# A change to a kernel

A Trainium2 kernel in raw Bass for eight cores. Each change is traced through the code before it is run; then its result is given, and at the end why.

## The inputs

From the reference program:

~~~python
kernel_name = 'mk_dlrm_tower_d1_rec_r8_1a91f6'
~~~

The reference program's inputs, by name, type and shape, before any split over the cores:

~~~text
dense_ctx: float32 [2048, 16]
ids: int32 [2048, 32]
tbl_0: float32 [1000, 256]
tbl_1: float32 [12500, 256]
tbl_2: float32 [1250, 256]
tbl_3: float32 [12500, 256]
tbl_4: float32 [1000, 256]
tbl_5: float32 [1000, 256]
tbl_6: float32 [1000, 256]
tbl_7: float32 [1000, 256]
tbl_8: float32 [12500, 256]
tbl_9: float32 [1250, 256]
tbl_10: float32 [1000, 256]
tbl_11: float32 [1250, 256]
tbl_12: float32 [1000, 256]
tbl_13: float32 [1250, 256]
tbl_14: float32 [1250, 256]
tbl_15: float32 [12500, 256]
tbl_16: float32 [1250, 256]
tbl_17: float32 [12500, 256]
tbl_18: float32 [1250, 256]
tbl_19: float32 [1250, 256]
tbl_20: float32 [12500, 256]
tbl_21: float32 [1000, 256]
tbl_22: float32 [12500, 256]
tbl_23: float32 [12500, 256]
tbl_24: float32 [1250, 256]
tbl_25: float32 [1000, 256]
tbl_26: float32 [1250, 256]
tbl_27: float32 [1250, 256]
tbl_28: float32 [1250, 256]
tbl_29: float32 [1000, 256]
tbl_30: float32 [1000, 256]
tbl_31: float32 [1000, 256]
W_top1: float32 [512, 512]
b_top1: float32 [512]
W_top2: float32 [512, 256]
b_top2: float32 [256]
W_top3: float32 [256, 1]
~~~

## The kernel

This version passes the check below.

~~~python
from contextlib import ExitStack
import concourse.bass as bass
from concourse import mybir
from concourse.alu_op_type import AluOpType as ALU
NCORES = 8
P = 128
NFIELD = 32
NDIM = 256
NCHUNK = NDIM // P
NDENSE = 16
NSLOT = P // NFIELD
NPAIR = NFIELD * (NFIELD - 1) // 2
NCLASS = 2
NROW = NFIELD // NCLASS
SKEW = NFIELD + NCLASS
RUN = SKEW // 2
NPICK = P
SIZES = (16, 16, 16, 8, 8)
PARTS = ((0, 1), (2,), (3,), (4,))
PAIR = 2 * NFIELD
UNIT = 2
SINGLES = 2
ROUND = 4
RING = 16
AHEAD = 4
LOAD_BEHIND = (1, 4)
NHID = (4, 512, 256)
BATCH_BEFORE_DOTS = {"pick": 2}
BATCH_AFTER_DOTS = {"turn": 0, "features": 4}
LATE_BATCH_BEFORE_DOTS = {"pick": 2, "features": 7}
LATE_BATCH_AFTER_DOTS = {"turn": 0}
PART_BEFORE_DOTS = {"score": 12}
PART_AFTER_DOTS = {"layer1a": 4, "layer1b": 6, "flip": 8, "layer2": 10, "layer3": 14}
TILED_BEFORE_DOTS = {"score": 10}
TILED_AFTER_DOTS = {"layer1a": 4, "layer1b": 4, "flip": 6, "layer2": 8, "layer3": 12}
def pair_rows():
    rows = []
    for start in range(0, (NPAIR + NDENSE) // NCLASS, NPICK):
        for a in range(NCLASS):
            for feature in range(start, start + NPICK):
                n, k = divmod(feature, RUN)
                row, field = divmod(SKEW * n + k + 1, NFIELD)
                i, j = sorted((NCLASS * row + a, field))
                rows.append(NPAIR + n if i == j else i * (NFIELD - 1) - i * (i - 1) // 2 + j - i - 1)
    return rows
def batches():
    return [(sum(SIZES[:b]), n) for b, n in enumerate(SIZES)]
def part_ranges():
    starts = [first for first, n in batches()]
    return [(starts[p[0]], sum(SIZES[b] for b in p)) for p in PARTS]
def plan(ngroup):
    sizes = [UNIT] * ((ngroup - SINGLES) // UNIT) + [1] * SINGLES
    units = [(sum(sizes[:u]), n) for u, n in enumerate(sizes)]
    rounds = [(first, ROUND) for first in range(0, ngroup - ROUND, ROUND)] + [(ngroup - ROUND, ROUND - 1), (ngroup - 1, 1)]
    ends = [first + n for first, n in batches()]
    part_ends = [first + n for first, n in part_ranges()]
    last, last_part = len(ends) - 1, len(part_ends) - 1
    def stages_at(unit, of_batch, of_late_batch, of_part, of_tiled_part):
        first, n = unit
        at = [(stage, b) for b in range(last)
              for stage, after in (of_batch if b < last - 1 else of_late_batch).items()
              if first < ends[b] + after <= first + n]
        at += [(stage, p) for p in range(last_part - 1)
               for stage, after in (of_part if len(PARTS[p]) > 1 else of_tiled_part).items()
               if first < part_ends[p] + after <= first + n]
        return at
    stages = []
    for u, unit in enumerate(units):
        stages.append(("rows", u))
        stages += stages_at(unit, BATCH_BEFORE_DOTS, LATE_BATCH_BEFORE_DOTS, PART_BEFORE_DOTS,
                            TILED_BEFORE_DOTS)
        stages += [("dots", w) for w in (u - 1, u) if w >= 0 and (sum(units[w]) in ends) == (w == u)]
        stages += stages_at(unit, BATCH_AFTER_DOTS, LATE_BATCH_AFTER_DOTS, PART_AFTER_DOTS,
                            TILED_AFTER_DOTS)
    stages.append(("finish", last_part))
    return units, rounds, stages
def dlrm_tower(nc, early, table, consts, out):
    fp32 = mybir.dt.float32
    int32 = mybir.dt.int32
    uint32 = mybir.dt.uint32
    ACT = mybir.ActivationFunctionType
    ngroup = early.shape[1] - P - 1
    units, rounds, stages = plan(ngroup)
    batch = batches()
    nbatch, nunit = len(batch), len(units)
    last = nbatch - 1
    K1, nhid1, nhid2 = NHID
    M1 = nhid1 // P
    NHALF = K1 // NCLASS
    assert NHALF == 2 and NROW == NDENSE
    part = part_ranges()
    npart = len(part)
    last_part = npart - 1
    part_of = {b: p for p, of in enumerate(PARTS) for b in of}
    samples = [n * NSLOT for first, n in part]
    tiles = [P // n for n in samples]
    outs1 = [nhid1 // t for t in tiles]
    outs2 = [nhid2 // t for t in tiles]
    assert all(n * t == P for n, t in zip(samples, tiles))
    NXP = 2
    HALF_ROWS = NROW // NHALF
    unit_of_end = {first + n: u for u, (first, n) in enumerate(units)}
    round_ending = {unit_of_end[first + n]: r for r, (first, n) in enumerate(rounds)}
    round_of = {g: r for r, (first, n) in enumerate(rounds) for g in range(first, first + n)}
    batch_of = {g: b for b, (first, n) in enumerate(batch) for g in range(first, first + n)}
    ctx = ExitStack()
    with ctx:
        def sb(name, shape, dt=fp32):
            return ctx.enter_context(nc.sbuf_tensor(name, shape, dt))
        def pb(name, shape):
            return ctx.enter_context(nc.psum_tensor(name, shape, fp32))
        def sem(name):
            return ctx.enter_context(nc.semaphore(name))
        early_sb = sb("early_sb", [P, ngroup + 1 + P], int32)
        places_sb = early_sb[:, 0:ngroup + 1]
        ident = early_sb[:, ngroup + 1:].bitcast(fp32)
        row_of = sb("row_of", [P, ngroup], int32)
        rows = sb("rows", [P, ngroup, NDIM])
        rows_t = sb("rows_t", [P, RING, NCHUNK, P])
        dots = [sb(f"dots{b}", [P, NROW, NFIELD]) for b in range(nbatch)]
        square = [sb(f"square{b}", [P, 1 + NROW * SKEW]) for b in range(nbatch)]
        feat = sb("feat", [P, nbatch, NROW * RUN])
        consts_sb = sb("consts_sb", list(consts.shape))
        ncap = 1 + nbatch * NROW
        small_sizes = sorted({n for n in samples if n < P})
        widths = [ncap, M1, nhid2, nhid2, K1 * nhid1, M1 * nhid2]
        for n in small_sizes:
            widths += [nhid1 * n // P, nhid2 * n // P, nhid2 * n // P, n]
        starts = [sum(widths[:i]) for i in range(len(widths) + 1)]
        fields = [consts_sb[:, left:right] for left, right in zip(starts, starts[1:])]
        cap_dense, bias1_t, bias2, weight3, w1_flat, w2_flat = fields[0:6]
        small_parts = {n: fields[6 + 4 * i:10 + 4 * i] for i, n in enumerate(small_sizes)}
        w1_sb = w1_flat.rearrange("p (k n) -> p k n", n=nhid1)
        w2_sb = w2_flat.rearrange("p (k n) -> p k n", n=nhid2)
        feat_t = sb("feat_t", [P, K1, ngroup * NSLOT])
        sum1 = [sb(f"sum1_{p}", [P, outs1[p]]) for p in range(npart)]
        hid1 = [sb(f"hid1_{p}", [P, outs1[p]]) for p in range(npart)]
        weighed = [sb(f"weighed{p}", [P, outs2[p]]) for p in range(npart)]
        part_score = sb("part_score", [P, npart])
        y_row = sb("y_row", [1, ngroup * NSLOT])
        xp = [pb(f"xp{i}", [P, UNIT, NCHUNK, P]) for i in range(NXP)]
        gp = [pb(f"gp{i}", [P, ROUND * P]) for i in range(2)]
        mlp = [pb(f"mlp{i}", [P, nhid1]) for i in range(4)]
        early_loaded = sem("early_loaded")
        consts_loaded = sem("consts_loaded")
        row_of_ready = sem("row_of_ready")
        gathered = [sem(f"gathered{u}") for u in range(nunit)]
        transposed = sem("transposed")
        rows_t_act = sem("rows_t_act")
        rows_t_dve = sem("rows_t_dve")
        multiplied = sem("multiplied")
        dots_act = sem("dots_act")
        dots_dve = sem("dots_dve")
        turned = sem("turned")
        feat_ready = sem("feat_ready")
        first_ready = sem("first_ready")
        feat_transposed = sem("feat_transposed")
        feat_t_ready = sem("feat_t_ready")
        layer1_done = sem("layer1_done")
        sum1_ready = sem("sum1_ready")
        flipped = sem("flipped")
        hid1_ready = sem("hid1_ready")
        layer2_done = sem("layer2_done")
        part_score_ready = sem("part_score_ready")
        layer3_done = sem("layer3_done")
        y_ready = sem("y_ready")
        y_stored = sem("y_stored")
        def features_psum(b, h):
            return (xp[0][:, 0, 0, :], mlp[3][:, 0:P])[h] if b == last else mlp[1 + 2 * h][:, 0:P]
        def layer1_psum(p):
            return gp[0][:, 0:outs1[p]] if p == last_part else mlp[0][:, 0:outs1[p]]
        def flip_psum(p):
            return xp[0][:, 0, 0, 0:outs1[p]] if p == last_part else mlp[1][:, 0:outs1[p]]
        def layer2_psum(p):
            return xp[1][:, 0, 0, 0:outs2[p]] if p == last_part else mlp[2][:, 0:outs2[p]]
        def layer3_psum(p):
            return gp[1][0:1, 0:samples[p]] if p == last_part else mlp[3][0:1, 0:samples[p]]
        def sample_range(first, n):
            return slice(first * NSLOT, (first + n) * NSLOT)
        def rows_t_taken(engine, u):
            if u % 2 == 0:
                engine.wait_ge(rows_t_act, u // 2 + 1)
            else:
                engine.wait_ge(rows_t_dve, u // 2 + 1)
        def rows_t_at(u):
            first, n = units[u]
            return rows_t[:, first % RING:first % RING + n, :, :]
        def round_dots(r, slot):
            q = slice(NFIELD * slot, NFIELD * (slot + 1))
            first, n = rounds[r]
            b = batch_of[first]
            start = first - batch[b][0]
            block = gp[r % 2][q, 0:n * P].rearrange("p (g f) -> p g f", f=P)[:, :, q]
            return dots[b][q, start:start + n, :], block
        def rounds_upto(b):
            return sum(batch_of[first] <= b for first, n in rounds)
        def y_place(p):
            return y_row[0:1, sample_range(*part[p])]
        block = ctx.enter_context(nc.Block())
        @block.sync
        def _(sp):
            sp.dma_start(early_sb[:, :], early).then_inc(early_loaded, 16)
            sp.wait_ge(y_ready, npart)
            sp.dma_start(out.rearrange("b w -> w b"), y_row[:, :]).then_inc(y_stored, 16)
            sp.wait_ge(y_stored, 16)
        @block.gpsimd
        def _(pool):
            pool.wait_ge(row_of_ready, 1)
            for u, (first, n) in enumerate(units):
                if u >= AHEAD:
                    pool.wait_ge(transposed, u - AHEAD + 1)
                for g in range(first, first + n):
                    pool.indirect_dma_start(
                        out=rows[:, g, :], out_offset=None, in_=table[:, :],
                        in_offset=bass.IndirectOffsetOnAxis(ap=row_of[:, g:g + 1].bitcast(uint32), axis=0),
                    ).then_inc(gathered[u], 16)
                if u in LOAD_BEHIND:
                    size = P // len(LOAD_BEHIND)
                    piece = slice(LOAD_BEHIND.index(u) * size, (LOAD_BEHIND.index(u) + 1) * size)
                    pool.dma_start(consts_sb[piece, :], consts[piece, :], single_packet=True).then_inc(consts_loaded, 16)
        @block.tensor
        def _(pe):
            def transpose_rows(u):
                first, n = units[u]
                pe.wait_ge(gathered[u], 16 * n)
                if u >= NXP:
                    rows_t_taken(pe, u - NXP)
                for h in range(n):
                    for c in range(NCHUNK):
                        done = nc.tensor.transpose(xp[u % NXP][:, h, c, :], rows[:, first + h, c * P:(c + 1) * P],
                                                   ident[:, :])
                done.then_inc(transposed, 1)
            def multiply_rows(u):
                first, n = units[u]
                rows_t_taken(pe, u)
                r = round_of[first]
                start = rounds[r][0]
                if first == start and r >= 2:
                    pe.wait_ge(dots_act, r - 1)
                    pe.wait_ge(dots_dve, r - 1)
                for g in range(first, first + n):
                    step = PAIR if batch_of[g] == last else P
                    for c in range(NCHUNK):
                        for q in range(0, P, step):
                            x = rows_t[:, g % RING, c, q:q + step]
                            at = (g - start) * P + q
                            done = nc.tensor.matmul(gp[r % 2][q:q + step, at:at + step], x, x,
                                                    start=(c == 0), stop=(c == NCHUNK - 1))
                if u in round_ending:
                    done.then_inc(multiplied, 1)
            def transpose_features(b, h):
                pe.wait_ge(feat_ready, b * NHALF + h + 1)
                pe.wait_ge(first_ready, b * NHALF + h + 1)
                if h == 0 and b > 0:
                    pe.wait_ge(feat_t_ready, b * NHALF)
                if h == 0 and b < last and part_of[b] > 0:
                    pe.wait_ge(y_ready, part_of[b])
                nc.tensor.transpose(features_psum(b, h), feat[:, b, h * NPICK:(h + 1) * NPICK],
                                    ident[:, :]).then_inc(feat_transposed, 1)
            def layer1_chunk(p, k):
                if k % NCLASS == 0:
                    pe.wait_ge(feat_t_ready, PARTS[p][-1] * NHALF + k // NCLASS + 1)
                n = samples[p]
                for j in range(tiles[p]):
                    done = nc.tensor.matmul(layer1_psum(p)[j * n:(j + 1) * n, :], feat_t[:, k, sample_range(*part[p])],
                                            w1_sb[:, k, j * outs1[p]:(j + 1) * outs1[p]],
                                            start=(k == 0), stop=(k == K1 - 1))
                if k == K1 - 1:
                    done.then_inc(layer1_done, 1)
            def flip(p):
                pe.wait_ge(sum1_ready, p + 1)
                for c in range(outs1[p] // P):
                    at = slice(c * P, (c + 1) * P)
                    done = nc.tensor.transpose(flip_psum(p)[:, at], sum1[p][:, at], ident[:, :])
                done.then_inc(flipped, 1)
            def layer2_bias(p):
                n = samples[p]
                for j in range(tiles[p]):
                    q = j * n
                    nc.tensor.matmul(layer2_psum(p)[q:q + n, :], ident[:, q:q + 1].broadcast_to([P, n]),
                                     bias2 if n == P else small_parts[n][1], start=True, stop=False)
            def layer2_chunks(p, chunks):
                n = samples[p]
                if 0 in chunks:
                    pe.wait_ge(hid1_ready, p + 1)
                for k in chunks:
                    had, c = divmod(k, M1 // tiles[p])
                    for j in range(tiles[p]):
                        done = nc.tensor.matmul(layer2_psum(p)[j * n:(j + 1) * n, :],
                                                hid1[p][:, c * P + had * n:c * P + (had + 1) * n],
                                                w2_sb[:, k, j * outs2[p]:(j + 1) * outs2[p]],
                                                start=False, stop=(k == M1 - 1))
                if M1 - 1 in chunks:
                    done.then_inc(layer2_done, 1)
            def layer3(p):
                pe.wait_ge(part_score_ready, p + 1)
                n = samples[p]
                nc.tensor.matmul(layer3_psum(p), part_score[:, p:p + 1], ident[:, :] if n == P else small_parts[n][3],
                                 start=True, stop=True).then_inc(layer3_done, 1)
            def finish(p):
                before = p - 1
                for k in range(K1):
                    layer1_chunk(before, k)
                for h in range(NHALF):
                    transpose_features(last, h)
                flip(before)
                for k in range(K1):
                    layer1_chunk(p, k)
                layer2_bias(before)
                layer2_chunks(before, range(0, M1 // 2))
                flip(p)
                layer2_bias(p)
                layer2_chunks(before, range(M1 // 2, M1))
                layer2_chunks(p, range(M1))
                layer3(before)
                layer3(p)
            pe.wait_ge(early_loaded, 16)
            for stage, at in stages:
                if stage == "rows":
                    transpose_rows(at)
                elif stage == "dots":
                    multiply_rows(at)
                elif stage == "features":
                    if at == 0:
                        pe.wait_ge(consts_loaded, 16 * len(LOAD_BEHIND))
                    for h in range(NHALF):
                        transpose_features(at, h)
                elif stage == "layer1a":
                    for k in range(0, K1 // 2):
                        layer1_chunk(at, k)
                elif stage == "layer1b":
                    for k in range(K1 // 2, K1):
                        layer1_chunk(at, k)
                elif stage == "flip":
                    flip(at)
                elif stage == "layer2":
                    layer2_bias(at)
                    layer2_chunks(at, range(M1))
                elif stage == "layer3":
                    layer3(at)
                elif stage == "finish":
                    finish(at)
        @block.scalar
        def _(act):
            def take_rows_t(u):
                if u % 2 == 0:
                    n = units[u][1]
                    act.wait_ge(transposed, u + 1)
                    nc.scalar.copy(rows_t_at(u), xp[u % NXP][:, 0:n, :, :]).then_inc(rows_t_act, 1)
            def take_dots(u):
                if u in round_ending:
                    r = round_ending[u]
                    act.wait_ge(multiplied, r + 1)
                    for slot in (0, 1):
                        done = nc.scalar.copy(*round_dots(r, slot))
                    done.then_inc(dots_act, 1)
            def pick(b):
                skewed = square[b][:, 2:2 + (NROW - 1) * SKEW].rearrange("p (r s) -> p r s", s=SKEW)
                run = feat[:, b, :].rearrange("p (r k) -> p r k", k=RUN)
                for h in range(NHALF):
                    act.wait_ge(turned, b * NHALF + h + 1)
                    r = slice(h * HALF_ROWS, min((h + 1) * HALF_ROWS, NROW - 1))
                    nc.scalar.copy(run[:, r, 1:], skewed[:, r, 0:RUN - 1]).then_inc(feat_ready, 1)
            def take_flip(p):
                act.wait_ge(flipped, p + 1)
                if samples[p] == P:
                    for c in range(M1):
                        at = slice(c * P, (c + 1) * P)
                        done = nc.scalar.activation(hid1[p][:, at], flip_psum(p)[:, at], ACT.Relu,
                                                    bias=bias1_t[:, c:c + 1])
                else:
                    done = nc.scalar.activation(hid1[p][:, :], flip_psum(p), ACT.Relu)
                done.then_inc(hid1_ready, 1)
            def take_layer3(p):
                act.wait_ge(layer3_done, p + 1)
                nc.scalar.copy(y_place(p), layer3_psum(p)).then_inc(y_ready, 1)
            def finish(p):
                pick(last)
                take_flip(p - 1)
                take_flip(p)
                take_layer3(p - 1)
                take_layer3(p)
            for stage, at in stages:
                if stage == "rows":
                    take_rows_t(at)
                elif stage == "dots":
                    take_dots(at)
                elif stage == "pick":
                    pick(at)
                elif stage == "flip":
                    take_flip(at)
                elif stage == "layer3":
                    take_layer3(at)
                elif stage == "finish":
                    finish(at)
        @block.vector
        def _(dve):
            def take_rows_t(u):
                if u % 2 == 1:
                    n = units[u][1]
                    dve.wait_ge(transposed, u + 1)
                    nc.vector.tensor_copy(rows_t_at(u), xp[u % NXP][:, 0:n, :, :]).then_inc(rows_t_dve, 1)
            def take_dots(u):
                if u in round_ending:
                    r = round_ending[u]
                    dve.wait_ge(multiplied, r + 1)
                    for slot in (2, 3):
                        done = nc.vector.tensor_copy(*round_dots(r, slot))
                    done.then_inc(dots_dve, 1)
            def turn(b):
                dve.wait_ge(dots_act, rounds_upto(b))
                dve.wait_ge(dots_dve, rounds_upto(b))
                if b == 0:
                    dve.wait_ge(consts_loaded, 16 * len(LOAD_BEHIND))
                for h in range(NHALF):
                    i = slice(h * NFIELD // NHALF, (h + 1) * NFIELD // NHALF)
                    nc.vector.transpose(
                        square[b][:, i.start * NROW:i.stop * NROW].rearrange("p (i g) -> p i g", g=NROW),
                        dots[b][:, :, i].rearrange("p g i -> p i g")).then_inc(turned, 1)
                skewed = square[b][:, 1:].rearrange("p (r s) -> p r s", s=SKEW)
                run = feat[:, b, :].rearrange("p (r k) -> p r k", k=RUN)
                for h in range(NHALF):
                    dve.wait_ge(turned, b * NHALF + h + 1)
                    r = slice(h * HALF_ROWS, (h + 1) * HALF_ROWS)
                    at = 1 + b * NROW
                    nc.vector.scalar_tensor_tensor(run[:, r, 0], skewed[:, r, 0], cap_dense[:, 0:1],
                                                   cap_dense[:, at + r.start:at + r.stop],
                                                   ALU.min, ALU.add).then_inc(first_ready, 1)
            def take_features(b, h):
                n = batch[b][1]
                dve.wait_ge(feat_transposed, b * NHALF + h + 1)
                mine = feat_t[:, h * NCLASS:(h + 1) * NCLASS, sample_range(*batch[b])]
                every = features_psum(b, h).rearrange("p (s a g) -> p a s g", a=NCLASS, g=NROW)
                nc.vector.tensor_copy(mine.rearrange("p a (s g) -> p a s g", g=n),
                                      every[:, :, :, 0:n]).then_inc(feat_t_ready, 1)
            def take_layer1(p):
                dve.wait_ge(layer1_done, p + 1)
                if samples[p] == P:
                    done = nc.vector.tensor_copy(sum1[p][:, :], layer1_psum(p))
                else:
                    done = nc.vector.tensor_tensor(sum1[p][:, :], layer1_psum(p), small_parts[samples[p]][0], ALU.add)
                done.then_inc(sum1_ready, 1)
            def take_score(p):
                dve.wait_ge(layer2_done, p + 1)
                nc.vector.scalar_tensor_tensor(weighed[p][:, :], layer2_psum(p), 0.0,
                                               weight3 if samples[p] == P else small_parts[samples[p]][2],
                                               ALU.max, ALU.mult,
                                               accum_out=part_score[:, p:p + 1]).then_inc(part_score_ready, 1)
            def finish(p):
                turn(last)
                take_layer1(p - 1)
                for h in range(NHALF):
                    take_features(last, h)
                take_layer1(p)
                take_score(p - 1)
                take_score(p)
            dve.wait_ge(early_loaded, 16)
            nc.vector.tensor_tensor(row_of[:, :], places_sb[:, 0:ngroup],
                                    places_sb[:, ngroup:].broadcast_to([P, ngroup]), ALU.add).then_inc(row_of_ready, 1)
            for b, (first, n) in enumerate(batch):
                if n < NROW:
                    nc.vector.memset(dots[b][:, n:, :], 0.0)
            for stage, at in stages:
                if stage == "rows":
                    take_rows_t(at)
                elif stage == "dots":
                    take_dots(at)
                elif stage == "turn":
                    turn(at)
                elif stage == "features":
                    for h in range(NHALF):
                        take_features(at, h)
                elif stage == "layer1b":
                    take_layer1(at)
                elif stage == "score":
                    take_score(at)
                elif stage == "finish":
                    finish(at)
def kernel(**inputs):
    import numpy as np
    import concourse.bacc as bacc
    from concourse.bass_utils import run_bass_kernel_spmd
    x = {name: np.asarray(a) for name, a in inputs.items()}
    tables = [x[f"tbl_{n}"] for n in range(NFIELD)]
    samples = x["ids"].shape[0] // NCORES
    groups = batches()
    starts = np.cumsum([0] + [t.shape[0] for t in tables[:-1]]).astype(np.int32)
    def by_partition(a):
        return np.ascontiguousarray(a.reshape(-1, P, a.shape[1]).transpose(1, 0, 2))
    b1, b2, w3 = x["b_top1"], x["b_top2"], x["W_top3"]
    small = [b1.reshape(-1, P).T, np.tile(b2.reshape(1, -1), (P, 1)), np.tile(w3.reshape(1, -1), (P, 1))]
    tiled = []
    for s in sorted({n * NSLOT for first, n in part_ranges() if n * NSLOT < P}):
        tiles = P // s
        tiled += [np.repeat(a.reshape(tiles, -1), s, axis=0) for a in (b1, b2, w3)]
        tiled.append(np.tile(np.eye(s, dtype=np.float32), (tiles, 1)))
    table = np.concatenate(tables, axis=0)
    shared = [np.concatenate(small, axis=1).astype(np.float32)]
    shared += [by_partition(a).reshape(P, -1) for a in (x["W_top1"][pair_rows()], x["W_top2"])]
    eye = np.eye(P, dtype=np.float32).view(np.int32)
    in_maps = []
    for c in range(NCORES):
        ids, dense = [], np.zeros((NSLOT, NCLASS, NROW, 1 + len(groups) * NDENSE), np.float32)
        dense[:, 0, :, 0] = np.finfo(np.float32).max
        for b, (first, n) in enumerate(groups):
            own = slice(c * samples + first * NSLOT, c * samples + (first + n) * NSLOT)
            ids.append(x["ids"][own].reshape(NSLOT, n, NFIELD).transpose(0, 2, 1).reshape(P, n))
            dense[:, 1, 0:n, 1 + b * NDENSE:1 + (b + 1) * NDENSE] = x["dense_ctx"][own].reshape(NSLOT, n, NDENSE)
        places = np.concatenate(ids + [np.tile(starts, NSLOT)[:, None]], axis=1)
        in_maps.append({"early": np.concatenate([places, eye], axis=1), "table": table,
                        "consts": np.concatenate([dense.reshape(P, -1), *shared, *tiled], axis=1)})
    nc = bacc.Bacc("TRN2", target_bir_lowering=False, num_devices=NCORES)
    aps = {name: nc.dram_tensor(name, a.shape, mybir.dt.from_np(a.dtype), kind="ExternalInput").ap()
           for name, a in in_maps[0].items()}
    out = nc.dram_tensor("y", (samples, 1), mybir.dt.float32, kind="ExternalOutput").ap()
    dlrm_tower(nc, aps["early"], aps["table"], aps["consts"], out)
    r = run_bass_kernel_spmd(nc, in_maps, core_ids=list(range(NCORES)))
    return np.concatenate([r.results[c]["y"] for c in range(NCORES)], axis=0)
~~~

## The check

Each version is built for the chip and then run in the instruction-level simulator with its race detector on. The run must end, and the outputs must be finite and agree with the reference within bounds. A version can fail by a data race, a semaphore race, a deadlock, NaN or inf, wrong values, a read of memory that it has not written, or a refusal by the build. The simulator fills memory that was never written with NaN and refuses most reads of bytes that still belong to an earlier tile.

## Change 1, to the kernel above

~~~diff
--- before.py
+++ after.py
@@ -20,7 +20,7 @@
 PAIR = 2 * NFIELD
 UNIT = 2
 SINGLES = 2
-ROUND = 4
+ROUND = 8
 RING = 16
 AHEAD = 4
 LOAD_BEHIND = (1, 4)
@@ -51,7 +51,8 @@
 def plan(ngroup):
     sizes = [UNIT] * ((ngroup - SINGLES) // UNIT) + [1] * SINGLES
     units = [(sum(sizes[:u]), n) for u, n in enumerate(sizes)]
-    rounds = [(first, ROUND) for first in range(0, ngroup - ROUND, ROUND)] + [(ngroup - ROUND, ROUND - 1), (ngroup - 1, 1)]
+    rounds = [(first, ROUND) for first in range(0, ngroup - ROUND, ROUND)]
+    rounds += [(ngroup - 8, 4), (ngroup - 4, 3), (ngroup - 1, 1)]
     ends = [first + n for first, n in batches()]
     part_ends = [first + n for first, n in part_ranges()]
     last, last_part = len(ends) - 1, len(part_ends) - 1
@@ -140,7 +141,7 @@
         y_row = sb("y_row", [1, ngroup * NSLOT])
         xp = [pb(f"xp{i}", [P, UNIT, NCHUNK, P]) for i in range(NXP)]
         gp = [pb(f"gp{i}", [P, ROUND * P]) for i in range(2)]
-        mlp = [pb(f"mlp{i}", [P, nhid1]) for i in range(4)]
+        mlp = [pb(f"mlp{i}", [P, nhid1]) for i in range(2)]
         early_loaded = sem("early_loaded")
         consts_loaded = sem("consts_loaded")
         row_of_ready = sem("row_of_ready")
@@ -166,15 +167,15 @@
         y_ready = sem("y_ready")
         y_stored = sem("y_stored")
         def features_psum(b, h):
-            return (xp[0][:, 0, 0, :], mlp[3][:, 0:P])[h] if b == last else mlp[1 + 2 * h][:, 0:P]
+            return xp[0][:, 0, 0, :] if b == last and h == 0 else mlp[1][:, h * P:(h + 1) * P]
         def layer1_psum(p):
             return gp[0][:, 0:outs1[p]] if p == last_part else mlp[0][:, 0:outs1[p]]
         def flip_psum(p):
-            return xp[0][:, 0, 0, 0:outs1[p]] if p == last_part else mlp[1][:, 0:outs1[p]]
+            return xp[0][:, 0, 0, 0:outs1[p]] if p == last_part else mlp[0][:, 0:outs1[p]]
         def layer2_psum(p):
-            return xp[1][:, 0, 0, 0:outs2[p]] if p == last_part else mlp[2][:, 0:outs2[p]]
+            return xp[1][:, 0, 0, 0:outs2[p]] if p == last_part else mlp[1][:, NHALF * P:NHALF * P + outs2[p]]
         def layer3_psum(p):
-            return gp[1][0:1, 0:samples[p]] if p == last_part else mlp[3][0:1, 0:samples[p]]
+            return gp[1][0:1, 0:samples[p]] if p == last_part else mlp[0][0:1, 0:samples[p]]
         def sample_range(first, n):
             return slice(first * NSLOT, (first + n) * NSLOT)
         def rows_t_taken(engine, u):
@@ -253,13 +254,13 @@
                 pe.wait_ge(first_ready, b * NHALF + h + 1)
                 if h == 0 and b > 0:
                     pe.wait_ge(feat_t_ready, b * NHALF)
-                if h == 0 and b < last and part_of[b] > 0:
-                    pe.wait_ge(y_ready, part_of[b])
                 nc.tensor.transpose(features_psum(b, h), feat[:, b, h * NPICK:(h + 1) * NPICK],
                                     ident[:, :]).then_inc(feat_transposed, 1)
             def layer1_chunk(p, k):
                 if k % NCLASS == 0:
                     pe.wait_ge(feat_t_ready, PARTS[p][-1] * NHALF + k // NCLASS + 1)
+                if k == 0 and 0 < p < last_part:
+                    pe.wait_ge(y_ready, p)
                 n = samples[p]
                 for j in range(tiles[p]):
                     done = nc.tensor.matmul(layer1_psum(p)[j * n:(j + 1) * n, :], feat_t[:, k, sample_range(*part[p])],
~~~

### Trace

1. The diff, in order.
 - `ROUND = 8`: the width of `gp` and the number of groups per round.
 - `plan`: a new `rounds` list with a tail of 4, 3 and 1.
 - `mlp`: 2 tensors instead of 4.
 - `features_psum`: both halves in `mlp[1]` at columns `h*P`, except the last batch's half 0 in `xp[0]`.
 - `flip_psum`: `mlp[1]` becomes `mlp[0]`. `layer2_psum`: `mlp[2]` becomes `mlp[1]` from column 256. `layer3_psum`: `mlp[3]` becomes `mlp[0]`.
 - `transpose_features`: the `y_ready` wait is removed.
 - `layer1_chunk`: gains `if k == 0 and 0 < p < last_part: pe.wait_ge(y_ready, p)`.

2. Rounds. `ngroup` is 16+16+16+8+8 = 64. `range(0, 56, 8)` gives firsts 0, 8, ..., 48, then (56,4), (60,3), (63,1): 10 rounds covering 64 groups. Units are 31 pairs and 2 singles with ends 2, 4, ..., 62, 63, 64, so every round end (8, ..., 56, 60, 63, 64) is a unit end. No round crosses a batch: batch 3 is 48..55, and batch 4 is rounds 7, 8 and 9. `rounds_upto` gives 2, 4, 6, 7, 10. The counts agree.

3. PSUM space. `gp` is 1024 fp32 = 4 KiB = 2 banks each, 4 in all. `xp` is 2*2*128 = 512 fp32 = 1 bank each, 2 in all. `mlp` is 512 fp32, 1 bank each, 2 in all. That makes 8 banks, exactly the capacity.

4. Does a matmul into `gp` cross a bank? `at = (g - start) * P + q` with width 128 or 64: group 3 ends at column 512 and group 4 starts at 512. No crossing. Each pair of `c` for one block runs with no other start on that bank and quadrant between them (the last batch's two steps lie in different quadrants), so accumulation holds.

5. Does a round overwrite `gp` before it is taken? Round r at its first unit waits `dots_act >= r - 1` and `dots_dve >= r - 1`, which means round r-2 has been copied. Round 2 waits for 1, round 9 waits for 8. `round_dots` reads `n*P` = 1024 columns over two banks; the Trainium skill (Advanced Engine Details and Errata) states that one instruction may read several PSUM banks. ACT takes partitions 0..63 and DVE 64..127, which are different quadrants. This closes.

6. Ring of `rows_t`: 16 groups are 8 units. The copy of unit u+8 waits for `transposed` u+9, whose transpose follows `multiply_rows(u)` on the tensor queue. A round now ends at most three units after u, and `take_dots` for it still precedes rows u+8. Closed.

7. Last part on `gp`. Rounds 8 and 9 use `gp[0]` and `gp[1]`. `layer1_psum(3)` on `gp[0]` follows `feat_t_ready` of batch 4, behind `turn(4)`, which waited for all 10 rounds. `layer3` on `gp[1]` comes later still. Closed.

8. `mlp[0]` sharing, part by part (samples 128, 64, 32, 32; `outs1` 512, 256, 128, 128). `flip(p)` writes over `layer1_psum(p)` after `sum1_ready` p+1, so DVE has read it. `layer3(p)` waits for `part_score_ready`, behind `layer2_done` and `hid1_ready`, so ACT has read the flip. `layer1(p+1)` waits for `y_ready` p+1, which is ACT's read of layer 3.

9. Can that new wait hang? `layer3(0)` is issued at group 32+14 = 46; `layer1a(1)` at 48+4 = 52 waits for `y_ready` 1. `layer3(1)` is at 60 and `layer1(2)` in `finish` waits for 2. ACT takes both at the same stages. No cycle.

10. `mlp[1]`: layer 2 against features. `layer2(0)` uses columns 256..511 at 42; its reader `take_score(0)` is on DVE at 44. `transpose_features(2, ...)` at 52 waits for `first_ready` from `turn(2)`, later on DVE than the score. For batch 3, features are at 63, after `layer3(1)` at 60 waited for score 1. In `finish`, `layer1_chunk(3, 2)` waits for the last `take_features` before `layer2_bias(2)`. No feature transpose falls between a layer-2 bias and its chunks, so no start clears those bits. Closed.

11. `mlp[1]`: half 0 against half 1. For b < last, `mlp[1][:, h * P:(h + 1) * P]` puts half 0 in columns 0..127 and half 1 in 128..255 of one 2 KiB bank, on all 128 partitions. Is DVE's read of half 0 ordered with the tensor engine's write of half 1?
 - The writer runs `transpose_features(0, 0)` then `transpose_features(0, 1)`. Half 1 waits for `feat_ready >= 2` and `first_ready >= 2`; the `feat_t_ready` wait stands under `h == 0 and b > 0`.
 - The reader, `take_features(0, 0)`, waits for `feat_transposed >= 1`, which half 0's transpose alone raises. It then reads columns 0..127.
 - Those `feat_ready` and `first_ready` increments come from `pick(0)` at group 18 and `turn(0)` at 16, before features at 20. Nothing makes half 1 wait for DVE's read, nor that read wait for half 1.

12. Is that a conflict with disjoint columns? The Trainium skill (PSUM) says a TensorE write and a VectorE read in one bank and quadrant at once raise a collision, disjoint columns included. The former layout used `mlp[1]` and `mlp[3]`, two banks. The same pattern repeats for batches 1, 2 and 3. The last batch escapes, with half 0 in `xp[0]`.

13. Weighing. Space, rounds, the ring, the reused `mlp[0]` and the layer-2 columns all hold, and no wait is unsatisfiable. The unordered bank access of step 11 is met at the first features stage, with half 1's transpose directly behind the half that wakes DVE. The values would probably still be right in a model without collisions, so the forecast is a data race reported as a PSUM bank conflict. The remaining doubt is whether the two accesses overlap as the checker judges them.

Verdict before the run: it fails with a data race (chance of passing: 14 in 100).

### Result

The version failed with a data race.

~~~text
PsumBankConflict: PSUM bank conflict (core 0): DVE READ(mlp1) and the earlier PE WRITE(mlp1) both use PSUM bank 7, partitions 0-31, and nothing orders them: the earlier instruction is PE instruction #78 and engine DVE is only synchronized with PE instructions through #77.
Prior Instruction I-396 :  PE Matmult wait:S[first_ready]>=2 out=[dt.float32@mlp1_set+128:[[512, 128], [1, 128]]] in=[dt.float32@early_sb_set+65:[[193, 128], [1, 128]], dt.float32@feat_set+128:[[1360, 128], [1, 128]]] start_tensor_calc=True stop_tensor_calc=True is_transpose=True tile_size=(128, 128) tile_position=(0, 0)  update:S[feat_transposed]++1
Current Instruction I-975 : DVE TensorCopy wait:S[feat_transposed]>=1 out=[dt.float32@feat_t_set:[[1024, 128], [256, 2], [1, 64]]] in=[dt.float32@mlp1_set:[[512, 128], [16, 2], [32, 4], [1, 16]]]  update:S[feat_t_ready]++1
~~~

## Trying a fix

Step 11 found this fault: on bank 7, PE #78 is half 1's transpose into `mlp1_set+128`, while DVE's half-0 copy waits only for `feat_transposed>=1`, which covers #77. Batches 0 to 3 share the pattern. A repair can make half 1 wait for that copy; all eight banks are taken.

~~~diff
--- before.py
+++ after.py
@@ -253,6 +253,6 @@
                 pe.wait_ge(feat_ready, b * NHALF + h + 1)
                 pe.wait_ge(first_ready, b * NHALF + h + 1)
-                if h == 0 and b > 0:
-                    pe.wait_ge(feat_t_ready, b * NHALF)
+                if b > 0 or h > 0:
+                    pe.wait_ge(feat_t_ready, b * NHALF + h)
                 nc.tensor.transpose(features_psum(b, h), feat[:, b, h * NPICK:(h + 1) * NPICK],
                                     ident[:, :]).then_inc(feat_transposed, 1)
~~~

Half 1 now waits for `feat_t_ready` 2b+1, which DVE raises after reading half 0, so the bank access is ordered in every batch. The new risk is a deadlock, but `take_features(b, 0)` needs only half 0's transpose and work issued earlier, in `finish` too. The other uses of `mlp[0]` and `mlp[1]` stand behind `sum1_ready`, `hid1_ready`, `part_score_ready`, `y_ready` or `feat_t_ready`. A fault hidden in the eight-group rounds is the smaller doubt. Chance of passing: 90 in 100.

The patched version passed the check.

The pass confirms that half 1's wait for `feat_t_ready` at `b * NHALF + h` orders the pair and brings no deadlock; the patched version was not run on a chip. It cures the fault and gives up the overlap of half 1's transpose with half 0's copy. In the last batch the wait adds more order than needed: half 0 lies in `xp[0]`. The rest of the change stays.

## Why change 1 failed

The rule is in the Trainium skill (PSUM): two engines on one bank and quadrant at once collide, disjoint columns included. Before the change `mlp[1 + 2 * h]` gave the halves of every batch but the last the separate banks `mlp[1]` and `mlp[3]`, so no wait between half 0's copy and half 1's transpose was needed.

The kernel's result on a chip would be at risk if the two accesses overlap: the skill reports an error status and wrong reads (not run here).

The trace in hindsight. The forecast before the run was right. Steps 11 and 12 decided it. One false detail, in step 5: "`round_dots` reads `n*P` = 1024 columns". The slice `[:, :, q]` keeps 32 of each 128 columns, so an 8-group round reads 256 elements per partition, spread over a span of 928 columns (7 * 128 + 32) inside the round's 1024; the two-bank point stands. The result settles step 13's doubt: the checker reports the pair because it is unordered. The pass of the patched version, which differs in one wait and its condition, fits steps 2 to 10, which found no other fault.

To carry over. When PSUM tensors are merged so that two pieces once in separate banks share one, check that each access is ordered with every access by another engine to the same bank and quadrant, before or after it, not just with the write of the piece it reads.
